# A change to a kernel

A Trainium2 kernel in raw Bass. Each change is traced through the code before it is run; then its result is given, and at the end why.

## The kernel

This version passes the check below. Parts that the changes do not touch are left out, as marked.

~~~python
from contextlib import ExitStack
import concourse.bass as bass
from concourse import mybir
F32 = mybir.dt.float32
U32 = mybir.dt.uint32
ALU = mybir.AluOpType
ACT = mybir.ActivationFunctionType
AX = mybir.AxisListType
P = 128
LN_EPS = 1e-5
ROUND = 12582912.0
TINY = 1e-12
# ... lines 13 to 20 left out
    def sb(self, name, shape, dt=F32):
        return self.ctx.enter_context(self.nc.sbuf_tensor(f"{self.stage}_{name}", shape, dt))
    def ps(self, name, shape, dt=F32):
        return self.ctx.enter_context(self.nc.psum_tensor(f"{self.stage}_{name}", shape, dt))
    def sem(self, name):
        self.sems.append(self.nc.alloc_semaphore(name=f"{self.stage}_{name}"))
        return self.sems[-1]
class Chain:
    def __init__(self, eng, sem, per):
        self.eng, self.sem, self.per, self.n, self.turn = eng, sem, per, 0, 0
    def start(self, turn):
        self.turn, self.n = turn, 0
# ... lines 33 to 41 left out
class Turn:
    def __init__(self, i, parity, half):
        self.i, self.parity, self.half = i, parity, half
    def __add__(self, k):
        p = self.parity + k
        return Turn(self.i + k, p % 2, self.half + p // 2)
    def within(self, n):
        return not isinstance(self.i, int) or 0 <= self.i < n
def turns(eng, body, first, loop_from, loop_to, last):
    for i in range(first, loop_from):
        body(Turn(i, i % 2, i // 2))
    with eng.Fori(0, (loop_to - loop_from) // 2) as j:
        for k in range(2):
            i = loop_from + k
            body(Turn(2 * j + i, i % 2, j + i // 2))
    for i in range(loop_to, last):
        body(Turn(i, i % 2, i // 2))
class Round:
# ... lines 60 to 64 left out
    def half(self, n):
# ... lines 66 to 77 left out
def finish_norm(nc, m, block, keep, s_stats):
    stats, mean, rstd = keep["stats"], keep["mean"], keep["rstd"]
    S, B, _ = stats.shape
# ... lines 81 to 109 left out
class MutualAhead:
# ... lines 111 to 142 left out
        self.s_const = m.sem("constants")
# ... lines 144 to 167 left out
    def constants(self, pool):
        nc, s_const, R, KC = self.nc, self.s_const, self.R, self.KC
        scale = float(self.D) ** -0.5
# ... lines 171 to 211 left out
def linear_attention(nc, io, keep, ahead):
# ... lines 213 to 217 left out
    N = G * S
    y_nat = keep["y"]
    with ExitStack() as ctx:
# ... lines 221 to 247 left out
        s_const = m.sem("constants")
# ... lines 249 to 315 left out
        def _(pe):
# ... lines 317 to 327 left out
            def project(t, chunks):
                u = t.parity
                for n in chunks:
                    if n == 0:
                        pe.wait_ge(s_xT[u], t.half * 16 + 16)
# ... lines 333 to 372 left out
            def turn(t):
                b, nxt = t, t + 1
                at_end = isinstance(t.i, int) and t.i == TURNS - 1
                if b.within(TURNS):
                    values_and_scores(b)
                for half in range(2):
                    if at_end:
                        if half == 0:
                            pe.wait_ge(ahead.s_const, ahead.CONST)
                        ahead.product(0, half)
                    if nxt.within(TURNS):
                        project(nxt, range(half * EC, (half + 1) * EC))
                        if isinstance(nxt.i, int) and nxt.i == 0 and half == 0:
                            products()
                    if b.within(TURNS):
                        sums(b, range(half * 2, half * 2 + 2))
# ... lines 389 to 443 left out
            def turn(t):
                prev, b, nxt = t + -1, t, t + 1
                if b.within(TURNS):
                    chain.start(b.i)
                    store_values(b)
                if prev.within(TURNS):
                    for q in range(G):
                        n = prev.i * G + q
                        nc.vector.bn_stats(at(keep["stats"], n), at(y_nat, n)).then_inc(s_stats, 1)
                for half in range(2):
                    if nxt.within(TURNS):
                        features(nxt, range(half * EC, (half + 1) * EC))
                        if isinstance(nxt.i, int) and nxt.i == 0 and half == 0:
                            dve.wait_ge(s_wvo, 1)
                            nc.vector.tensor_copy(w_vo[:], ps_v[:, 0, :].rearrange("p (c d) -> p c d", c=KC))
                            nc.vector.tensor_copy(b_vo[:], ps_o[0:S, 0, 0:D]).then_inc(s_wvo_sb, 1)
                            dve.wait_ge(s_wvo_sb, 1)
                            dve.sem_inc(s_y, 1)
                    if b.within(TURNS):
                        divide(b, range(half * 2, half * 2 + 2))
                if b.within(TURNS):
                    dve.wait_ge(s_y, b.i * G + (G + 2))
                    dve.sem_inc(s_res_free, 1)
                    chain.end()
            turns(dve, turn, -1, 1, TURNS - 1, TURNS + 1)
        finish_norm(nc, m, block, keep, s_stats)
def mutual_attention(nc, io, keep, ahead):
# ... lines 471 to 473 left out
    NP, N = B // 2, 2 * S
    SCALE = float(D) ** -0.5
# ... lines 476 to 480 left out
    with ExitStack() as ctx:
# ... lines 482 to 505 left out
        gate = m.sb("gate", [P, KC, N])
# ... lines 507 to 554 left out
        s_g = m.sem("gate_logits")
# ... lines 556 to 575 left out
        def _(pool):
            pool.sem_inc(s_mixed, 1)
            def turn(t):
                pool.wait_ge(s_cs_sb, 2 * t.i + 2)
                nc.gpsimd.tensor_tensor(diff[:], cs[:, 0:KC, :], cs[:, KC:2 * KC, :], ALU.subtract).then_inc(s_diff, 1)
                pool.wait_ge(s_gate, t.i + 1)
                pool.wait_ge(s_diff, t.i + 1)
                nc.gpsimd.tensor_tensor(mix[:], gate[:], diff[:], ALU.mult).then_inc(s_mix, 1)
                pool.wait_ge(s_mix, t.i + 1)
                pool.wait_ge(s_out, 2 * t.i + 2)
                nc.gpsimd.tensor_tensor(mixed[:], mix[:], cs[:, KC:2 * KC, :], ALU.add).then_inc(s_mixed, 1)
            turns(pool, turn, 0, 0, NP, NP)
        @block.scalar
        def _(act):
            act.wait_ge(s_mul, 1)
            nc.scalar.copy(a_w[:, 0], banks[:, 0:2, 0:D + 1]).then_inc(s_mul_sb, 1)
            def weights(n, h):
# ... lines 593 to 600 left out
                for c in range(CH):
                    last = nc.scalar.activation(p2[:, c, :], ps_sub[:, c, :], ACT.Exp, bias=nmx2[:, c:c + 1],
                                                scale=SCALE, accum_out=sum2[:, c:c + 1])
                last.then_inc(s_e2, 1)
            def turn(t):
# ... lines 606 to 622 left out
                if t.within(NP):
                    act.wait_ge(s_g, t.i + 1)
                    for c in range(KC):
                        last = nc.scalar.activation(gate_e[:, c, :], ps_gate[:, c, :], ACT.Exp,
                                                    bias=neg_bg[:, c:c + 1], scale=-1.0)
# ... lines 628 to 630 left out
        def _(dve):
            def normalise(t):
                for h in range(2):
                    b = 2 * t.i + h
                    nc.vector.tensor_scalar(xn[:, t.parity, h, :], at(y_nat, b), mean[:, bass.ds(b, 1)],
                                            rstd[:, bass.ds(b, 1)], ALU.subtract, ALU.mult).then_inc(s_xn, 1)
# ... lines 637 to 645 left out
            def first_maximum(n, h):
                i = 2 * n.i + h
                dve.wait_ge(s_s1, i + 1)
                nc.vector.reduce_max(mx1[:], ps_s1[0:S, 0:L], AX.X).then_inc(s_mx1, 1)
# ... lines 650 to 653 left out
                nc.vector.tensor_tensor(nmx1[:], ps_col, whole1[:], ALU.subtract).then_inc(s_mx1, 1)
            def second_maximum(n, h):
                i = 2 * n.i + h
                dve.wait_ge(s_s2, i + 1)
                nc.vector.reduce_max(mx2[:], ps_sub, AX.X).then_inc(s_mx2, 1)
# ... lines 659 to 677 left out
            def turn(t):
                prev, nxt, far = t + -1, t + 1, t + 2
                if prev.within(NP):
# ... lines 681 to 683 left out
                    nc.vector.reciprocal(gate[:], gate_e[:]).then_inc(s_gate, 1)
                if nxt.within(NP):
# ... lines 686 to 691 left out
                    for h in range(2):
                        b = 2 * nxt.i + h
                        nc.vector.tensor_scalar(at(y_nat, b), at(y_nat, b), mean[:, bass.ds(b, 1)],
                                                rstd[:, bass.ds(b, 1)], ALU.subtract, ALU.mult).then_inc(s_xn_kept, 1)
# ... lines 696 to 730 left out
        def _(pe):
# ... lines 732 to 782 left out
            def scores(n, h):
                v = n.parity
                if h == 0:
                    pe.wait_ge(s_u_sb, 2 * n.i + 2)
                    pe.wait_ge(s_ctx[v], 48 * n.half + 48)
# ... lines 788 to 801 left out
            def turn(t):
# ... lines 803 to 831 left out
                if t.within(NP):
# ... lines 833 to 836 left out
                    last.then_inc(s_g, 1)
            turns(pe, turn, -1, 2, NP - 2, NP + 1)
        finish_norm(nc, m, block, keep, s_stats)
def routed_ffn(nc, io, keep):
    B, S, D = io["x"].shape
    E, _, H = io["L0_ffn_w1"].shape
# ... lines 843 to 845 left out
    GROUPS = B // G
# ... lines 847 to 851 left out
    with ExitStack() as ctx:
        m = Names(nc, ctx, "moe")
        ident = m.sb("ident", [P, P])
        before = m.sb("before", [S, S])
# ... lines 856 to 907 left out
        sem = m.sem
        s_w, s_b1, s_const, s_zero = sem("weights"), sem("b1_loaded"), sem("constants"), sem("zeros")
        s_xg, s_xg_out, s_spare = sem("rows_normalised"), [sem(f"rows{v}_stored") for v in range(2)], sem("spare_rows_stored")
        s_T, s_T_sb, s_lgp, s_lg = sem("rows_transposed"), sem("rowsT_stored"), sem("logits_summed"), sem("logits")
        s_topv, s_top, s_topf, s_hot = sem("top_values"), sem("top_numbers"), sem("top_floats"), sem("one_hot")
# ... lines 913 to 974 left out
        def _(pool):
# ... lines 976 to 1031 left out
            def gather(t):
# ... lines 1033 to 1038 left out
                nc.gpsimd.indirect_dma_start(
                    out=xe[:, v, :], out_offset=None, in_=x_rows[:],
                    in_offset=bass.IndirectOffsetOnAxis(ap=place[:, v:v + 1], axis=0)).then_inc(s_xe[v], 16)
            def add(t):
                v = t.parity
                if not isinstance(t.i, int) or t.i > 1:
                    pool.wait_ge(s_added[v], 16 * t.half)
# ... lines 1046 to 1054 left out
            def turn(t):
                if (t + 4).within(E):
                    gather(t + 4)
                if t.within(E):
                    add(t)
            turns(pool, turn, -4, 2, E - 4, E)
        @block.scalar
        def _(act):
# ... lines 1063 to 1073 left out
            def expert(t):
                v = t.parity
                for h in range(2):
# ... lines 1077 to 1079 left out
                    for c in range(HC // 2):
                        k = h * HC // 2 + c
                        last = nc.scalar.activation(hT[:, v, k, :], ps_h[:, v, h, c * CAP:(c + 1) * CAP], ACT.Gelu,
                                                    bias=at(b1, t.i)[:, k:k + 1])
# ... lines 1084 to 1086 left out
        def _(pe):
# ... lines 1088 to 1130 left out
            def rowsT(e):
                v = e.phase % 2
                pe.wait_ge(s_xe[v], 16 * e.half(2) + 16)
# ... lines 1134 to 1163 left out
        def _(dve):
# ... lines 1165 to 1170 left out
            def route(t):
                g, nxt, far = t, t + 1, t + 2
                if far.within(GROUPS):
                    if not isinstance(far.i, int) or far.i > 1:
                        dve.wait_ge(s_xg_out[far.parity], 32 * far.half)
# ... lines 1176 to 1180 left out
                if nxt.within(GROUPS):
# ... lines 1182 to 1194 left out
                    last.then_inc(s_top, 1)
                    dve.wait_ge(s_top, nxt.i + 1)
# ... lines 1197 to 1205 left out
                if g.within(GROUPS):
# ... lines 1207 to 1215 left out
                    nc.vector.tensor_tensor(logit[:], top_v[:, v, :, 0:TOP],
                                            top_v[:, v, :, 0:1].to_broadcast([S, G, TOP]), ALU.subtract).then_inc(s_logit, 1)
# ... lines 1218 to 1236 left out
            def expert(t):
# ... lines 1238 to 1245 left out
                if not isinstance(t.i, int) or t.i > 1:
                    dve.wait_ge(s_added[v], 16 * t.half(2))
# ... lines 1248 to 1278 left out
def causal_heads(nc, io, keep):
    B, S, D = io["x"].shape
    NH = io["L1_attn_m"].shape[0]
# ... lines 1282 to 1287 left out
    HALF = NH // 2
    RING = 4
    SCALE = float(D) ** -0.5
    LOW = -1e30
    y_nat, mean, rstd = keep["y"], keep["mean"], keep["rstd"]
    with ExitStack() as ctx:
# ... lines 1294 to 1298 left out
        bias = m.sb("bias", [S, NH, S])
        in_head = m.sb("in_head", [P, HC])
        parity = m.sb("parity", [P, 2])
# ... lines 1302 to 1327 left out
        sem = m.sem
        s_w, s_const, s_head, s_ones = sem("weights"), sem("constants"), sem("head_masks"), sem("values_preset")
# ... lines 1330 to 1333 left out
        s_s, s_sc, s_mx = sem("scores"), sem("scores_biased"), sem("maxima")
        s_low, s_p = sem("maxima_subtracted"), sem("weights_ready")
        s_t, s_t_sb = sem("weights_transposed"), sem("weightsT_stored")
        s_o, s_raw, s_nat = sem("values_summed"), sem("sums_kept"), sem("sums_transposed")
# ... lines 1338 to 1347 left out
        def _(pool):
# ... lines 1349 to 1359 left out
            for n in range(NH):
                j, c, e = n // PER, n % PER // 2, n % 2
                nc.gpsimd.tensor_scalar(bias[:, n, :], rel[:], by_slot[:, j, c, e:e + 1], None, ALU.mult).then_inc(s_rel, 1)
# ... lines 1363 to 1365 left out
            def turn(t):
                for h in range(2):
                    half = slice(h * HALF, (h + 1) * HALF)
                    pool.wait_ge(s_mx, 2 * t.i + (h + 1))
                    pool.wait_ge(s_p, 2 * t.i + (h + 1))
                    nc.gpsimd.tensor_tensor(low[:, half], sc[:, half], mx[:, half].unsqueeze(2).to_broadcast([S, HALF, S]),
                                            ALU.subtract).then_inc(s_low, 1)
            turns(pool, turn, 0, 0, B, B)
        @block.scalar
        def _(act):
            act.sem_inc(s_p, 2)
            def weightsT(b, h):
                act.wait_ge(s_t, 2 * b.i + (h + 3))
                if h == 0 and (not isinstance(b.i, int) or b.i > 0):
                    act.wait_ge(s_o, b.i)
                nc.scalar.copy(probT[:, h * HALF:(h + 1) * HALF].rearrange("p (a n) s -> p a (n s)", a=2),
                               ps_sc[:, 2 * h:2 * h + 2]).then_inc(s_t_sb, 1)
            def weights(b, h):
                half = slice(h * HALF, (h + 1) * HALF)
                act.wait_ge(s_low, 2 * b.i + (h + 1))
                act.wait_ge(s_t, 2 * b.i + (h + 1))
                nc.scalar.activation(prob[:, half], low[:, half], ACT.Exp).then_inc(s_p, 1)
            def turn(t):
                b, nxt, far = t, t + 1, t + 2
                if nxt.within(B):
                    act.wait_ge(s_v, nxt.i + 1)
                    if not isinstance(nxt.i, int) or nxt.i > 1:
                        act.wait_ge(s_o, nxt.i - 1)
# ... lines 1394 to 1400 left out
                if far.within(B):
                    act.wait_ge(s_k, far.i + 1)
                    for e in range(2):
                        last = nc.scalar.activation(k_par[:, :, e, :], ps_k, ACT.Copy, scale=parity[:, e:e + 1])
# ... lines 1405 to 1415 left out
            turns(act, turn, -2, 0, B - 2, B)
        @block.vector
        def _(dve):
            dve.wait_ge(s_head, 3)
            nc.vector.reduce_sum(parity[:], in_head[:].rearrange("p (j e) -> p e j", e=2), AX.X).then_inc(s_par, 1)
            dve.sem_inc(s_att, 1)
            def biased(b, h):
                half = slice(h * HALF, (h + 1) * HALF)
                dve.wait_ge(s_s, b.i + 1)
                if not isinstance(b.i, int) or b.i > 0:
                    dve.wait_ge(s_low, 2 * b.i + (h - 1))
                nc.vector.scalar_tensor_tensor(
                    out=sc[:, half].rearrange("p (a n) s -> p a (n s)", a=2), in0=ps_sc[:, 2 * h:2 * h + 2], scalar=SCALE,
                    in1=bias[:, half].rearrange("p (a n) s -> p a (n s)", a=2),
                    op0=ALU.mult, op1=ALU.add).then_inc(s_sc, 1)
                dve.wait_ge(s_sc, 2 * b.i + (h + 1))
                nc.vector.reduce_max(mx[:, half], sc[:, half], AX.X).then_inc(s_mx, 1)
            def turn(t):
# ... lines 1434 to 1450 left out
                if far.within(B):
                    if not isinstance(far.i, int) or far.i >= RING:
                        dve.wait_ge(s_sum, far.i - (RING - 1))
                    nc.vector.tensor_scalar(xn[:, far.phase, :], at(y_nat, far.i), mean[:, bass.ds(far.i, 1)],
                                            rstd[:, bass.ds(far.i, 1)], ALU.subtract, ALU.mult).then_inc(s_xn, 1)
# ... lines 1456 to 1458 left out
                if b.within(B):
                    dve.wait_ge(s_o, b.i + 1)
# ... lines 1461 to 1463 left out
        def _(pe):
# ... lines 1465 to 1469 left out
            def scores(b):
# ... lines 1471 to 1481 left out
                last.then_inc(s_s, 1)
# ... lines 1483 to 1492 left out
            def sums(b):
# ... lines 1494 to 1501 left out
                last.then_inc(s_o, 1)
# ... lines 1503 to 1543 left out
def relative_cross(nc, io, keep):
# ... lines 1545 to 1549 left out
    NH = D // HD
# ... lines 1551 to 1562 left out
    GROUPS = NH // QUAD
    TILE = 2 * HD
    SCALE = float(HD) ** -0.5
# ... lines 1566 to 1568 left out
    with ExitStack() as ctx:
# ... lines 1570 to 1584 left out
        parity = m.sb("parity", [P, 2])
# ... lines 1586 to 1615 left out
        sem = m.sem
        s_w, s_const, s_head, s_zero = sem("weights"), sem("constants"), sem("head_masks"), sem("zeros_in_dram")
# ... lines 1618 to 1625 left out
        s_s, s_add, s_neg, s_p = sem("scores"), sem("scores_added"), sem("maxima_negated"), sem("weights_ready")
# ... lines 1627 to 1638 left out
        NUMBER = {what: n for n, (_, what) in enumerate(JOBS)}
# ... lines 1640 to 1643 left out
        def share(n, v, kind):
            return sum(who == kind and v in (None, k % 2) for k, (who, _) in enumerate(JOBS[:n]))
        def before(t, n, v=None):
# ... lines 1647 to 1669 left out
        def _(sp):
# ... lines 1671 to 1691 left out
            def turn(t):
# ... lines 1693 to 1695 left out
                if after.within(B):
# ... lines 1697 to 1699 left out
                    sp.dma_start(ctx_T[:, after.parity], io["ctxT"].rearrange("b (c p) l -> p b c l", p=P)[
                        :, bass.ds(after.i, 1)].rearrange("p b c l -> p (b c) l")).then_inc(s_ctx[after.parity], 16)
                if nxt.within(B):
# ... lines 1703 to 1706 left out
                    sp.dma_start(r_key[:, nxt.parity], bass.AP(r_rows.tensor, r_rows[nxt.parity].offset + (S - 1),
                                                   [[NH * RW - 1, S], [RW, NH], [1, NEAR]])).then_inc(s_rkey[nxt.parity], 16)
                if prev.within(B):
# ... lines 1710 to 1714 left out
                    sp.dma_start(by_dist[:], bass.AP(p_rows.tensor, p_rows[v].offset,
# ... lines 1716 to 1718 left out
                if after.within(B):
                    if not isinstance(after.i, int) or after.i > 1:
                        sp.wait_ge(s_rkey[after.parity], 16 * after.half)
# ... lines 1722 to 1727 left out
            turns(sp, turn, -2, 3, B - 3, B + 1)
        @block.gpsimd
        def _(pool):
# ... lines 1731 to 1746 left out
            def turn(t):
                nxt, prev, after = t + 1, t + -1, t + 2
                if prev.within(B):
                    pool.wait_ge(s_p, GROUPS * prev.i + (GROUPS + 1))
                    if not isinstance(prev.i, int) or prev.i > 0:
                        pool.wait_ge(s_far_sum, prev.i)
                    nc.gpsimd.tensor_tensor(far[:], prob[:, prev.parity, :, 0:FAR],
                                            beyond[:].unsqueeze(1).to_broadcast([S, NH, FAR]), ALU.mult).then_inc(s_far, 1)
                if nxt.within(B):
                    wait_emptied(pool, t + -1, "q")
                    if not isinstance(nxt.i, int) or nxt.i > 1:
                        pool.wait_ge(s_s, PAIRS * (nxt.i - 1))
                    nc.gpsimd.tensor_tensor(q_par[:, nxt.parity].rearrange("p e c s -> p e (c s)"),
                                            qT[:, nxt.parity].rearrange("p c s -> p (c s)").unsqueeze(1).to_broadcast([P, 2, KC * S]),
                                            parity[:].unsqueeze(2).to_broadcast([P, 2, KC * S]), ALU.mult).then_inc(s_qh, 1)
                if after.within(B):
                    wait_emptied(pool, t, "r1")
                    pool.sem_inc(s_took, 1)
                    nc.gpsimd.tensor_copy(r_ext[:, :, 0:LEFT], r_ext[:, :, LEFT:LEFT + 1].to_broadcast([S, NH, LEFT])
                                          ).then_inc(s_rpad, 1)
                    pool.wait_ge(s_xn, after.i + 1)
                    pool.sem_inc(s_took, 1)
                    nc.gpsimd.tensor_tensor(at(y_nat, after.i), xn[:], bo[:], ALU.add).then_inc(s_xb, 1)
            turns(pool, turn, -2, 3, B - 3, B + 1)
        ON_ACT = ("xT", "r0", "r1", "k0", "k1", "d0", "d1")
        @block.scalar
        def _(act):
            act.wait_ge(s_ready, 1)
            act.sem_inc(s_p, 1)
            def empty(t, place):
# ... lines 1777 to 1792 left out
                else:
                    c = int(what[1])
                    nc.scalar.activation(kT[:, b.parity, c, :], bank(what)[:, 0:L], ACT.Identity,
                                         bias=k_bias[:, c:c + 1]).then_inc(s_job_sb[n % 2], 1)
# ... lines 1797 to 1804 left out
            def weights(t, g, k):
# ... lines 1806 to 1811 left out
                for j in range(2 * k, 2 * k + 2):
                    slot = QUAD * g + j
                    last = nc.scalar.activation(prob[:, t.parity, slot, :], ps_s[0:S, j, 0:L], ACT.Exp,
                                                bias=nmx[:, slot:slot + 1])
                if k == 1:
                    last.then_inc(s_p, 1)
            def turn(t):
                for g in range(GROUPS):
                    pt, pg = group(t, g)
                    empty(t, 4 * g)
                    transposed(pt, pg, 0)
                    weights(t, g, 0)
                    empty(t, 4 * g + 1)
                    transposed(pt, pg, 1)
                    weights(t, g, 1)
                    empty(t, 4 * g + 2)
                    transposed(pt, pg, 2)
                    empty(t, 4 * g + 3)
            turns(act, turn, -2, 3, B - 3, B + 1)
        @block.vector
        def _(dve):
# ... lines 1833 to 1839 left out
            tab(nc.vector.reduce_sum(parity[:], in_head[:].rearrange("p (j e) -> p e j", e=2), AX.X))
            tab(nc.vector.tensor_scalar(tab_diff[:], tabT[:, 0:ND], tabT[:, ND:ND + 1], None, ALU.subtract))
# ... lines 1842 to 1847 left out
            tab(nc.vector.tensor_tensor(tab_v[:], tab_v[:], tab_v_last[:], ALU.subtract))
# ... lines 1849 to 1884 left out
            def maxima(t, g, k):
# ... lines 1886 to 1888 left out
                if g == 0 and k == 0:
                    dve.wait_ge(s_rkey[t.parity], 16 * t.half + 16)
                bank = ps_s[0:S, 2 * k:2 * k + 2]
                two = slice(QUAD * g + 2 * k, QUAD * g + 2 * k + 2)
                dve.wait_ge(s_s, n + 1)
# ... lines 1894 to 1896 left out
                nc.vector.tensor_reduce(nmx[:, two], bank[:, :, 0:L], AX.X, ALU.max, negate=True).then_inc(s_neg, 1)
            def normalise(b):
# ... lines 1899 to 1902 left out
                nc.vector.tensor_scalar(xn[:], at(y_nat, b.i), mean[:, bass.ds(b.i, 1)],
                                        rstd[:, bass.ds(b.i, 1)], ALU.subtract, ALU.mult).then_inc(s_xn, 1)
            def turn(t):
                prev = t + -1
                if isinstance(t.i, int) and t.i == -2:
                    normalise(t + 2)
                for g in range(GROUPS):
                    maxima(t, g, 0)
                    maxima(t, g, 1)
                    if g == 1 and prev.within(B):
                        dve.wait_ge(s_pv, GROUPS * prev.i + GROUPS)
                        nc.vector.tensor_copy(raw[:], ps_raw).then_inc(s_att, 1)
                    for k in range(4):
                        if g == GROUPS - 1 and k == 3:
                            normalise(t + 3)
                        empty(t, 4 * g + k)
                    if g == 1 and prev.within(B):
                        dve.wait_ge(s_far, prev.i + 1)
                        dve.wait_ge(s_pdist, 16 * prev.i + 16)
                        nc.vector.reduce_sum(by_dist[:, :, 0], far[:], AX.X).then_inc(s_far_sum, 1)
            turns(dve, turn, -2, 3, B - 3, B + 1)
        @block.tensor
        def _(pe):
# ... lines 1926 to 1928 left out
            def fill(t, place):
# ... lines 1930 to 1949 left out
                elif what in ("k0", "k1"):
                    c = int(what[1])
                    if c == 0:
                        pe.wait_ge(s_ctx[b.parity], 16 * b.half + 16)
# ... lines 1954 to 1984 left out
            def scores(t, g):
# ... lines 1986 to 1991 left out
                for j in range(QUAD):
                    rows = slice(j * TILE, (j + 1) * TILE)
                    last = mm(ps_s[0:S, j, 0:L], q_par[rows, t.parity, g % 2, g // 2, :], kT[rows, t.parity, g // 2, :], 0, 1)
                    if j % 2:
                        last.then_inc(s_s, 1)
# ... lines 1997 to 2022 left out
            def turn(t):
                for g in range(GROUPS):
                    pt, pg = group(t, g)
                    scores(t, g)
                    fill(t, 4 * g)
                    sums(*group_before(t, g))
                    weightsT(pt, pg, 0)
                    fill(t, 4 * g + 1)
                    weightsT(pt, pg, 1)
                    fill(t, 4 * g + 2)
                    weightsT(pt, pg, 2)
                    fill(t, 4 * g + 3)
            turns(pe, turn, -2, 3, B - 3, B + 1)
        finish_norm(nc, m, block, keep, s_stats)
QMAX = 2.0 ** 15 - 1.0
def global_scale(nc, m, block, maxima, n_sem, sem_done, parts, scale, inverse, tag, unit=None):
    top = m.sb(f"{tag}_top", [parts, 1])
    all_top = m.sb(f"{tag}_all_top", [parts, 1])
    s_top, s_all, s_scale, s_inv = (m.sem(f"{tag}_{n}") for n in ("top", "all_top", "scaled", "inverted"))
    @block.vector
    def _(dve):
        dve.wait_ge(sem_done, n_sem)
        nc.vector.reduce_max(top[:], maxima, AX.X).then_inc(s_top, 1)
# ... lines 2046 to 2049 left out
        nc.vector.tensor_scalar(scale, all_top[:], 1.0 / QMAX, TINY, ALU.mult, ALU.max).then_inc(s_scale, 1)
        dve.wait_ge(s_scale, 1)
        nc.vector.reciprocal(inverse, scale).then_inc(s_inv, 1)
# ... lines 2053 to 2057 left out
    def _(pool):
        pool.wait_ge(s_top, 1)
        nc.gpsimd.partition_all_reduce(all_top[:], top[:], parts, bass.bass_isa.ReduceOp.max).then_inc(s_all, 1)
def quantised_ffn(nc, io, keep, out):
    B, S, D = io["x"].shape
    I = io["L1_ffn_w_up"].shape[0]
    BLOCK = 32
    KC, IC = D // P, I // P
    G = 4
    GROUPS = B // G
    N = G * S
    y_nat, mean, rstd = keep["y"], keep["mean"], keep["rstd"]
    up_rows = nc.dram_tensor("ffn_up", (GROUPS, P, IC, N), F32, kind="Internal").ap()
    with ExitStack() as outer:
        o = Names(nc, outer, "ffn")
        ident = o.sb("ident", [P, P])
        w_inT = o.sb("w_inT", [P, 2, KC, I])
# ... lines 2075 to 2080 stand in the diff
        both_scales = scales[:, 10:11]
        with ExitStack() as ctx:
            m = Names(nc, ctx, "ffw")
            w_in = m.sb("w_in", [P, 2, IC, D])
            w_d = m.sb("w_d", [P, KC, I])
            flat = [w_in[:, 0].rearrange("p c d -> p (c d)"), w_in[:, 1].rearrange("p c d -> p (c d)"),
                    w_d[:].rearrange("p c d -> p (c d)")]
            NB = I * D // P // BLOCK
            top = m.sb("top", [P, 3, NB])
# ... lines 2090 to 2095 left out
            s_const, s_q, s_t, s_t_sb = m.sem("constants"), m.sem("quantised"), m.sem("transposed"), m.sem("stored")
            s_wq = m.sem("weights_ready")
            s_shift, s_x, s_top = m.sem("shift"), m.sem("rows_normalised"), m.sem("row_maxima")
# ... lines 2099 to 2111 left out
            def _(dve):
# ... lines 2113 to 2116 left out
                for n in range(3):
# ... lines 2118 to 2120 left out
                    q(nc.vector.tensor_reduce(top[:, n], blocks, AX.X, ALU.max, apply_absolute_value=True))
# ... lines 2122 to 2124 left out
                    q(nc.vector.tensor_scalar(blocks, blocks, ROUND, ROUND, ALU.add, ALU.subtract))
                    nc.vector.tensor_tensor(blocks, blocks, wide(step_), ALU.mult).then_inc(s_wq, 1)
                def largest(t):
                    dve.wait_ge(s_x, t.i * G + G)
                    nc.vector.tensor_reduce(row_top[:, bass.ds(t.i, 1)], y_nat[:, bass.ds(t.i * G, G), :], AX.XY, ALU.max,
                                            apply_absolute_value=True).then_inc(s_top, 1)
                turns(dve, largest, 0, 0, GROUPS, GROUPS)
            def transposes():
                for n in range(2):
                    for k in range(KC):
                        for c0 in range(0, IC, 4):
                            cs = range(c0, min(c0 + 4, IC))
                            yield n, [w_in[:, n, c, k * P:(k + 1) * P] for c in cs], w_inT[:, n, k, c0 * P:(cs[-1] + 1) * P]
                for c in range(0, IC, 2):
# ... lines 2139 to 2141 left out
            def _(pe):
                pe.wait_ge(s_const, 2)
                for i, (n, tiles, _) in enumerate(transposes()):
# ... lines 2145 to 2147 left out
                    for e, tile in enumerate(tiles):
# ... lines 2149 to 2151 left out
            def _(act):
                act.wait_ge(s_shift, 1)
                with act.Fori(0, GROUPS) as g:
                    for q in range(G):
                        b = g * G + q
                        nc.scalar.activation(at(y_nat, b), at(y_nat, b), ACT.Identity, bias=shift[:, bass.ds(b, 1)],
                                             scale=rstd[:, bass.ds(b, 1)]).then_inc(s_x, 1)
                for i, (n, tiles, out) in enumerate(transposes()):
                    act.wait_ge(s_t, i + 1)
                    nc.scalar.copy(out, ps[:, i % 4, 0:len(tiles) * P]).then_inc(s_t_sb, 1)
            global_scale(nc, m, block, row_top[:], GROUPS, s_top, S, x_scale, x_inv, "x")
        with ExitStack() as ctx:
            m = Names(nc, ctx, "ffp")
# ... lines 2165 to 2180 stand in the diff
                    rows = y_nat[:, bass.ds(t.i * G, G), :]
                    if not isinstance(t.i, int) or t.i > 0:
                        dve.wait_ge(s_q, t.i)
                    nc.vector.tensor_scalar(xr[:], rows, x_inv, ROUND, ALU.mult, ALU.add).then_inc(s_r, 1)
                    dve.wait_ge(s_r, t.i + 1)
                    if not isinstance(t.i, int) or t.i > 1:
                        dve.wait_ge(s_t, KC * (t.i - 1))
                    nc.vector.tensor_scalar(xq[:, t.parity], xr[:], ROUND, x_scale, ALU.subtract, ALU.mult).then_inc(s_q, 1)
                def turn(t):
                    if not t.within(GROUPS):
                        quantise(t + 1)
                    if t.within(GROUPS):
                        for n in range(NH):
                            if n == MIDDLE and (t + 1).within(GROUPS):
                                quantise(t + 1)
                            k, c = n // IC, n % IC
# ... lines 2197 to 2203 stand in the diff
                    for c in range(KC):
                        act.wait_ge(s_t, KC * t.i + (c + 1))
                        nc.scalar.copy(xqT[:, t.parity, c, :], ps_x[:, c, 0:N]).then_inc(s_t_sb, 1)
                def turn(t):
                    if not t.within(GROUPS):
                        storeT(t + 1)
                    if t.within(GROUPS):
                        for n in range(NH):
                            if n == MIDDLE + 4 and (t + 1).within(GROUPS):
# ... lines 2213 to 2231 stand in the diff
                    pe.wait_ge(s_q, t.i + 1)
                    if not isinstance(t.i, int) or t.i > 0:
                        pe.wait_ge(s_t_sb, KC * t.i)
                    for c in range(KC):
                        for q in range(G):
                            last = nc.tensor.transpose(ps_x[:, c, q * S:(q + 1) * S], xq[:, t.parity, q, c * P:(c + 1) * P],
                                                       ident[0:S, 0:S])
                        last.then_inc(s_t, 1)
                def turn(t):
                    if not t.within(GROUPS):
                        rowsT(t + 1)
                    if t.within(GROUPS):
                        pe.wait_ge(s_t_sb, KC * t.i + KC)
                        for n in range(NH):
                            if n == MIDDLE + 4 and (t + 1).within(GROUPS):
                                rowsT(t + 1)
                            k, c = n // IC, n % IC
                            if not isinstance(t.i, int) or NH * t.i + n >= 4:
                                pe.wait_ge(s_top, (t.i - 1) * NH + (n + NH - 3))
                            for j in range(KC):
# ... lines 2252 to 2263 stand in the diff
            s_const = m.sem("constants")
            s_r, s_n, s_s, s_sr = (m.sem(n) for n in ("rounded", "whole_numbers", "sigmoids", "sigmoids_rounded"))
            s_g, s_top = m.sem("gated"), m.sem("maxima")
            block = ctx.enter_context(nc.Block())
            ROUND_16 = ROUND / 65536.0
            MOST = 65535.0 / 65536.0
            @block.scalar
# ... lines 2271 to 2289 stand in the diff
                nc.vector.memset(consts[:, 1:2], -ROUND).then_inc(s_const, 1)
                def largest(g):
                    dve.wait_ge(s_g, g + 1)
                    nc.vector.tensor_reduce(tops[:, g:g + 1], gate[:, g], AX.XY, ALU.max, apply_absolute_value=True).then_inc(s_top, 1)
                for g in range(GROUPS):
                    dve.wait_ge(s_s, g + 1)
                    nc.vector.tensor_scalar(sig[:, g % 3], sig[:, g % 3], MOST, ROUND_16, ALU.min, ALU.add).then_inc(s_sr, 1)
# ... lines 2297 to 2346 stand in the diff
        with ExitStack() as ctx:
            m = Names(nc, ctx, "ffd")
            orr = m.sb("rounded", [P, 2, IC, N])
            oq = m.sb("oq", [P, 2, IC, N])
            round_c = m.sb("round_c", [P, 1])
            ps_y = m.ps("ps_y", [P, 4, 512])
            halves = m.sb("halves", [S, G])
            diff = m.sb("diff", [S, G])
            both = m.sb("both", [S, G])
# ... lines 2356 to 2359 left out
            s_const, s_r, s_q, s_y, s_sum, s_stats = (m.sem(n) for n in (
                "constants", "rounded", "quantised", "summed", "rows_added", "stats_ready"))
# ... lines 2362 to 2365 left out
            def _(act):
                act.wait_ge(s_const, 1)
                def turn(t):
                    nxt = t + 1
                    if nxt.within(GROUPS):
                        if not isinstance(nxt.i, int) or nxt.i > 1:
                            act.wait_ge(s_q, nxt.i - 1)
                        nc.scalar.activation(orr[:, nxt.parity], gate[:, bass.ds(nxt.i, 1)].rearrange("p a c n -> p (a c) n"),
                                             ACT.Identity, bias=round_c[:], scale=o_inv).then_inc(s_r, 1)
                    if t.within(GROUPS):
                        v = t.parity
                        act.wait_ge(s_step, 4 * t.i + 4)
                        nc.scalar.activation(inv[:, v], spread[:, v], ACT.Ln, bias=eps[:]).then_inc(s_log, 1)
                        act.wait_ge(s_log, t.i + 1)
                        nc.scalar.activation(inv[:, v], inv[:, v], ACT.Exp, scale=-0.5).then_inc(s_rstd, 1)
                act.wait_ge(s_eps, 1)
                turns(act, turn, -1, 1, GROUPS - 1, GROUPS)
            @block.vector
            def _(dve):
                nc.vector.memset(round_c[:], ROUND).then_inc(s_const, 1)
                nc.vector.memset(eps[:], LN_EPS).then_inc(s_eps, 1)
                def quantise(t):
                    dve.wait_ge(s_r, t.i + 1)
                    if not isinstance(t.i, int) or t.i > 1:
                        dve.wait_ge(s_y, G * (t.i - 1))
                    nc.vector.tensor_scalar(oq[:, t.parity], orr[:, t.parity], ROUND, o_scale,
                                            ALU.subtract, ALU.mult).then_inc(s_q, 1)
                step = Chain(dve, s_step, 4)
                def moments(t):
                    v, of = t.parity, keep["stats"][:, bass.ds(t.i * G, G), :]
# ... lines 2396 to 2399 left out
                    step(nc.vector.tensor_tensor(diff[:], of[:, :, 1], of[:, :, 4], ALU.subtract))
# ... lines 2401 to 2405 left out
                def turn(t):
                    prev, nxt = t + -1, t + 1
                    if nxt.within(GROUPS):
                        quantise(nxt)
                    if prev.within(GROUPS):
                        dve.wait_ge(s_rstd, prev.i + 1)
                        for q in range(G):
                            b = prev.i * G + q
                            nc.vector.tensor_scalar(at(y_nat, b), at(y_nat, b), centre[:, prev.parity, q:q + 1],
                                                    inv[:, prev.parity, q:q + 1],
                                                    ALU.subtract, ALU.mult).then_inc(s_norm, 1)
                    if t.within(GROUPS):
                        for q in range(G):
                            b = t.i * G + q
                            dve.wait_ge(s_y, b + 1)
                            nc.vector.tensor_tensor(at(y_nat, b), at(y_nat, b), ps_y[0:S, q, 0:D], ALU.add).then_inc(s_sum, 1)
                            dve.wait_ge(s_sum, b + 1)
                            nc.vector.bn_stats(at(keep["stats"], b), at(y_nat, b)).then_inc(s_stats, 1)
                        moments(t)
                turns(dve, turn, -1, 1, GROUPS - 1, GROUPS + 1)
            @block.sync
            def _(sp):
                with sp.Fori(0, GROUPS) as g:
                    sp.wait_ge(s_norm, g * G + G)
                    sp.dma_start(out[bass.ds(g * G, G)].rearrange("b s d -> s b d"), y_nat[:, bass.ds(g * G, G), :]).then_inc(s_out, 16)
                sp.wait_ge(s_out, 16 * GROUPS)
            @block.tensor
            def _(pe):
                def turn(t):
                    pe.wait_ge(s_q, t.i + 1)
                    for q in range(G):
                        if not isinstance(t.i, int) or t.i > 0:
                            pe.wait_ge(s_sum, (t.i - 1) * G + (q + 1))
                        for c in range(IC):
                            last = nc.tensor.matmul(ps_y[0:S, q, 0:D], oq[:, t.parity, c, q * S:(q + 1) * S], w_dT[:, c, :],
                                                    start=(c == 0), stop=(c == IC - 1))
                        last.then_inc(s_y, 1)
                turns(pe, turn, 0, 2, GROUPS, GROUPS)
# ... lines 2444 to 2467 left out
def _interpolation(n_in, n_out, chunks):
# ... lines 2469 to 2474 left out
    whole = _np.zeros((n_in, n_out), _np.float32)
    _np.add.at(whole, (low, _np.arange(n_out)), 1 - part)
    _np.add.at(whole, (high, _np.arange(n_out)), part)
# ... lines 2478 to 2480 left out
    for c in range(chunks):
        r = rows if c == chunks - 1 else step
        out[:r, c] = whole[c * step:c * step + r]
# ... lines 2484 to 2509 left out
~~~

## The check

Each version is built for the chip and then run in the instruction-level simulator with its race detector on. The run must end, and the outputs must be finite and agree with the reference within bounds. A version can fail by a data race, a semaphore race, a deadlock, NaN or inf, wrong values, a read of memory that it has not written, or a refusal by the build. The simulator fills memory that was never written with NaN and refuses most reads of bytes that still belong to an earlier tile. The race detector takes semaphore waits and drains, with what follows from them, as order. Queue order serves between TensorE's matmuls and transposes, except in the row-tile case below; on another engine it does not order a compute instruction's write after an earlier compute instruction's read, whatever the distance. It also counts as data races, when nothing orders them, two engines on one PSUM bank and 32-partition quadrant, reads included; two matmuls from different row tiles of one tiling mode into one bank and quadrant; and two Pool instructions in which different Q7 cores both read or both write the same 16 partitions, the cores being counted from each operand's start partition. A wait on an engine's compute instruction covers its earlier compute instructions. Most reads of SBUF or PSUM bytes last written under another tensor's name are refused, padding included.

## Change 1, to the kernel above

~~~diff
--- before.py
+++ after.py
@@ -2075,6 +2075,8 @@
         w_dT = o.sb("w_dT", [P, IC, D])
         scales = o.sb("scales", [P, 12])
         gate = o.sb("gate", [P, GROUPS, IC, N])
+        up = o.sb("up_kept", [P, 3, IC, N])
+        KEPT = range(GROUPS - 3, GROUPS)
         x_scale, x_inv = scales[0:S, 0:1], scales[0:S, 1:2]
         (u_scale, u_inv), (g_scale, g_inv), (a_scale, a_inv), (o_scale, o_inv) = (
             (scales[:, 2 * n:2 * n + 1], scales[:, 2 * n + 1:2 * n + 2]) for n in range(1, 5))
@@ -2165,16 +2167,18 @@
             xr = m.sb("xr", [S, G, D])
             xq = m.sb("xq", [S, 2, G, D])
             xqT = m.sb("xqT", [P, 2, KC, N])
-            up = m.sb("up", [P, 2, IC, N])
             tops = m.sb("tops", [P, 2, GROUPS, IC])
             ps_x = m.ps("ps_x", [P, 2, 512])
             ps_h = m.ps("ps_h", [P, 4, 512])
             s_r, s_q, s_t, s_t_sb = m.sem("rounded"), m.sem("quantised"), m.sem("transposed"), m.sem("xT_stored")
             s_h, s_top, s_h_sb = m.sem("hidden"), m.sem("maxima"), m.sem("hidden_stored")
-            s_up = [m.sem(f"up{v}_in_dram") for v in range(2)]
+            s_up = [m.sem(f"up{v}_in_dram") for v in range(3)]
             block = ctx.enter_context(nc.Block())
             NH = 2 * IC
             MIDDLE = IC // 2
+            def groups(turn, first):
+                for i in range(first, GROUPS):
+                    turn(Turn(i, i % 2, i // 2))
             @block.vector
             def _(dve):
                 def quantise(t):
@@ -2197,7 +2201,7 @@
                             dve.wait_ge(s_h_sb, NH * t.i + (n + 1))
                             nc.vector.tensor_reduce(at(tops[:, k], t.i)[:, c:c + 1], ps_h[:, n % 4, 0:N], AX.X, ALU.max,
                                                     apply_absolute_value=True).then_inc(s_top, 1)
-                turns(dve, turn, -1, 1, GROUPS - 1, GROUPS)
+                groups(turn, -1)
             @block.scalar
             def _(act):
                 def storeT(t):
@@ -2213,19 +2217,19 @@
                                 storeT(t + 1)
                             k, c = n // IC, n % IC
                             act.wait_ge(s_h, NH * t.i + (n + 1))
-                            if n == 0 and (not isinstance(t.i, int) or t.i > 1):
-                                act.wait_ge(s_up[t.parity], 16 * t.half)
-                            out = up[:, t.parity, c, :] if k == 0 else gate[:, bass.ds(t.i, 1), c, :].rearrange("p a n -> p (a n)")
+                            if n == 0 and t.i > 2:
+                                act.wait_ge(s_up[t.i % 3], 16 * (t.i // 3))
+                            out = up[:, t.i % 3, c, :] if k == 0 else gate[:, bass.ds(t.i, 1), c, :].rearrange("p a n -> p (a n)")
                             nc.scalar.copy(out, ps_h[:, n % 4, 0:N]).then_inc(s_h_sb, 1)
-                turns(act, turn, -1, 1, GROUPS - 1, GROUPS)
+                groups(turn, -1)
             @block.sync
             def _(sp):
-                def turn(t):
-                    sp.wait_ge(s_h_sb, NH * t.i + IC)
-                    sp.dma_start(up_rows[bass.ds(t.i, 1)].rearrange("g p c n -> p (g c) n"), up[:, t.parity]).then_inc(s_up[t.parity], 16)
-                turns(sp, turn, 0, 0, GROUPS, GROUPS)
-                for v in range(2):
-                    sp.wait_ge(s_up[v], 16 * GROUPS // 2)
+                for t in range(GROUPS):
+                    if t not in KEPT:
+                        sp.wait_ge(s_h_sb, NH * t + IC)
+                        sp.dma_start(up_rows[t], up[:, t % 3]).then_inc(s_up[t % 3], 16)
+                for v in range(3):
+                    sp.wait_ge(s_up[v], 16 * len([t for t in range(GROUPS) if t not in KEPT and t % 3 == v]))
             @block.tensor
             def _(pe):
                 def rowsT(t):
@@ -2252,12 +2256,11 @@
                                 last = nc.tensor.matmul(ps_h[:, n % 4, 0:N], w_inT[:, k, j, c * P:(c + 1) * P],
                                                         xqT[:, t.parity, j, :], start=(j == 0), stop=(j == KC - 1))
                             last.then_inc(s_h, 1)
-                turns(pe, turn, -1, 1, GROUPS - 1, GROUPS)
+                groups(turn, -1)
             global_scale(nc, m, block, tops[:, 0].rearrange("p g c -> p (g c)"), NH * GROUPS, s_top, P, u_scale, u_inv, "u")
             global_scale(nc, m, block, tops[:, 1].rearrange("p g c -> p (g c)"), NH * GROUPS, s_top, P, g_scale, g_inv, "g")
         with ExitStack() as ctx:
             m = Names(nc, ctx, "ffs")
-            whole = m.sb("whole", [P, 3, IC, N])
             sig = m.sb("sig", [P, 3, IC, N])
             tops = m.sb("tops", [P, GROUPS])
             consts = m.sb("consts", [P, 2])
@@ -2271,19 +2274,17 @@
             def _(act):
                 act.wait_ge(s_const, 2)
                 def rounded(g):
-                    if g > 2:
-                        act.wait_ge(s_g, g - 2)
-                    nc.scalar.activation(whole[:, g % 3], gate[:, g], ACT.Identity, bias=consts[:, 0:1], scale=g_inv).then_inc(s_r, 1)
+                    nc.scalar.activation(gate[:, g], gate[:, g], ACT.Identity, bias=consts[:, 0:1], scale=g_inv).then_inc(s_r, 1)
                 rounded(0)
                 for g in range(GROUPS):
                     act.wait_ge(s_r, g + 1)
-                    nc.scalar.activation(whole[:, g % 3], whole[:, g % 3], ACT.Identity, bias=consts[:, 1:2]).then_inc(s_n, 1)
+                    nc.scalar.activation(gate[:, g], gate[:, g], ACT.Identity, bias=consts[:, 1:2]).then_inc(s_n, 1)
                     if g + 1 < GROUPS:
                         rounded(g + 1)
                     act.wait_ge(s_n, g + 1)
                     if g > 2:
                         act.wait_ge(s_g, g - 2)
-                    nc.scalar.activation(sig[:, g % 3], whole[:, g % 3], ACT.Sigmoid, scale=g_scale).then_inc(s_s, 1)
+                    nc.scalar.activation(sig[:, g % 3], gate[:, g], ACT.Sigmoid, scale=g_scale).then_inc(s_s, 1)
             @block.vector
             def _(dve):
                 nc.vector.memset(consts[:, 0:1], ROUND).then_inc(s_const, 1)
@@ -2297,50 +2298,56 @@
                     if g:
                         largest(g - 1)
                     dve.wait_ge(s_sr, g + 1)
-                    nc.vector.scalar_tensor_tensor(out=gate[:, g], in0=sig[:, g % 3], scalar=ROUND_16, in1=whole[:, g % 3],
+                    nc.vector.scalar_tensor_tensor(out=gate[:, g], in0=sig[:, g % 3], scalar=ROUND_16, in1=gate[:, g],
                                                    op0=ALU.subtract, op1=ALU.mult).then_inc(s_g, 1)
                 largest(GROUPS - 1)
             global_scale(nc, m, block, tops[:], GROUPS, s_top, P, a_scale, a_inv, "a", unit=g_scale)
         with ExitStack() as ctx:
             m = Names(nc, ctx, "ffo")
-            up = m.sb("up", [P, 3, IC, N])
-            gr = m.sb("gr", [P, 3, IC, N])
             tops = m.sb("tops", [P, GROUPS])
-            round_c = m.sb("round_c", [P, 1])
+            consts = m.sb("consts", [P, 2])
             s_const, s_ur, s_gr, s_uq, s_o, s_top = (m.sem(n) for n in (
                 "constants", "up_rounded", "gate_rounded", "up_whole", "multiplied", "maxima"))
             s_up = [m.sem(f"up{g}_loaded") for g in range(GROUPS)]
             block = ctx.enter_context(nc.Block())
+            ORDER = list(KEPT) + [g for g in range(GROUPS) if g not in KEPT]
+            HOME = [g % 3 for g in KEPT]
             @block.sync
             def _(sp):
-                for g in range(GROUPS):
-                    if g > 2:
-                        sp.wait_ge(s_o, g - 2)
-                    sp.dma_start(up[:, g % 3], up_rows[g]).then_inc(s_up[g], 16)
+                for n in range(len(KEPT), GROUPS):
+                    sp.wait_ge(s_o, n - 2)
+                    sp.dma_start(up[:, HOME[n % 3]], up_rows[ORDER[n]]).then_inc(s_up[n], 16)
             @block.scalar
             def _(act):
-                act.wait_ge(s_const, 2)
-                for g in range(GROUPS):
-                    if g > 2:
-                        act.wait_ge(s_o, g - 2)
-                    nc.scalar.activation(gr[:, g % 3], gate[:, g], ACT.Identity, bias=round_c[:], scale=a_inv).then_inc(s_gr, 1)
-                    act.wait_ge(s_up[g], 16)
-                    nc.scalar.activation(up[:, g % 3], up[:, g % 3], ACT.Identity, bias=round_c[:], scale=u_inv).then_inc(s_ur, 1)
+                act.wait_ge(s_const, 3)
+                for n, g in enumerate(ORDER):
+                    mine = up[:, HOME[n % 3]]
+                    nc.scalar.activation(gate[:, g], gate[:, g], ACT.Identity, bias=consts[:, 0:1], scale=a_inv).then_inc(s_gr, 1)
+                    if n >= len(KEPT):
+                        act.wait_ge(s_up[n], 16)
+                    nc.scalar.activation(mine, mine, ACT.Identity, bias=consts[:, 0:1], scale=u_inv).then_inc(s_ur, 1)
+                    if n % 2:
+                        act.wait_ge(s_ur, n + 1)
+                        nc.scalar.activation(mine, mine, ACT.Identity, bias=consts[:, 1:2]).then_inc(s_uq, 1)
             @block.vector
             def _(dve):
-                nc.vector.memset(round_c[:], ROUND).then_inc(s_const, 1)
+                nc.vector.memset(consts[:, 0:1], ROUND).then_inc(s_const, 1)
+                nc.vector.memset(consts[:, 1:2], -ROUND).then_inc(s_const, 1)
                 nc.vector.tensor_tensor(both_scales, a_scale, u_scale, ALU.mult).then_inc(s_const, 1)
-                def largest(g):
-                    dve.wait_ge(s_o, g + 1)
-                    nc.vector.tensor_reduce(tops[:, g:g + 1], gate[:, g], AX.XY, ALU.max, apply_absolute_value=True).then_inc(s_top, 1)
-                for g in range(GROUPS):
-                    dve.wait_ge(s_ur, g + 1)
-                    nc.vector.tensor_scalar(up[:, g % 3], up[:, g % 3], ROUND, None, ALU.subtract).then_inc(s_uq, 1)
-                    if g:
-                        largest(g - 1)
-                    dve.wait_ge(s_gr, g + 1)
-                    dve.wait_ge(s_uq, g + 1)
-                    nc.vector.scalar_tensor_tensor(out=gate[:, g], in0=gr[:, g % 3], scalar=ROUND, in1=up[:, g % 3],
+                def largest(n):
+                    dve.wait_ge(s_o, n + 1)
+                    nc.vector.tensor_reduce(tops[:, n:n + 1], gate[:, ORDER[n]], AX.XY, ALU.max,
+                                            apply_absolute_value=True).then_inc(s_top, 1)
+                for n, g in enumerate(ORDER):
+                    mine = up[:, HOME[n % 3]]
+                    if n % 2 == 0:
+                        dve.wait_ge(s_ur, n + 1)
+                        nc.vector.tensor_scalar(mine, mine, ROUND, None, ALU.subtract).then_inc(s_uq, 1)
+                    if n:
+                        largest(n - 1)
+                    dve.wait_ge(s_gr, n + 1)
+                    dve.wait_ge(s_uq, n + 1)
+                    nc.vector.scalar_tensor_tensor(out=gate[:, g], in0=gate[:, g], scalar=ROUND, in1=mine,
                                                    op0=ALU.subtract, op1=ALU.mult).then_inc(s_o, 1)
                 largest(GROUPS - 1)
             global_scale(nc, m, block, tops[:], GROUPS, s_top, P, o_scale, o_inv, "o", unit=both_scales)
~~~

### Trace

Step 1. The hunks, in order.
- Outer names: new `up` = `o.sb("up_kept", [P, 3, IC, N])` and `KEPT = range(GROUPS - 3, GROUPS)`.
- Block "ffp": its own two-slot `up` goes, `s_up` grows from two semaphores to three, and `groups(turn, first)` replaces `turns` on DVE, ACT and PE by a plain unrolled loop. ACT writes `up[:, t.i % 3, c, :]` and waits on `s_up[t.i % 3]`. SP stores only groups outside KEPT.
- Block "ffs": `whole` goes, and the rounded gate is kept in `gate[:, g]` in place. ACT's wait on `s_g` before rounding goes.
- Block "ffo": its `up` and `gr` go, and `round_c` becomes `consts` with two columns. Groups run in `ORDER` with slots `HOME[n % 3]`. The subtraction of ROUND is shared: ACT for odd n, DVE for even n, both counting `s_uq`.

Step 2. Turn arithmetic in "ffp". `groups(turn, -1)` starts with `Turn(-1, 1, -1)`. `t + 1` has p = 2, so it is `Turn(0, 0, 0)`, which is right. Every `t.i` is now an int, so `t.i > 2` and `t.i % 3` are legal. At t = -1, `within(GROUPS)` is false and only `quantise`, `storeT` and `rowsT` run, as the printed `if not t.within(GROUPS)` says. The waits in those helpers count by t.i and do not depend on which loop calls them.

Step 3. Is a slot of `up` overwritten before it has been stored? At t = 3, n = 0, ACT waits `s_up[0]` >= 16, that is, the store of group 0. At t = 7 it waits `s_up[1]` >= 32, that is, groups 1 and 4. The earlier user t - 3 of any slot is below GROUPS - 3, so it is never in KEPT and its store exists. Each semaphore carries one slot's DMAs. The next store on the slot waits for `s_h_sb` of a later group, which comes after ACT's wait on the earlier store, so two DMAs are never in flight on one of these semaphores. The last group GROUPS - 1 waits for group GROUPS - 4, the last one stored. This closes on `act.wait_ge(s_up[t.i % 3], 16 * (t.i // 3))`.

Step 4. SP's source and end. `sp.wait_ge(s_h_sb, NH * t + IC)` covers the IC copies of up for group t. `up_rows[t]` is [P, IC, N] and so is `up[:, t % 3]`. The closing waits count 16 for each stored group of each residue, which matches the issues. The rows are therefore in DRAM before the block ends.

Step 5. Space. `up_kept` adds 3·IC·N·4 bytes per partition to every block, while "ffp" loses two slots, "ffs" three and "ffo" six. "ffw" and "ffd" only gain. The values of IC, N and GROUPS are not printed, so no total can be formed.

Step 6. "ffs" in place. For g = 0, ACT writes `gate[:, 0]` and increments `s_r`. It waits `s_r` >= 1, subtracts ROUND in place (`s_n`), rounds g = 1 in other bytes, waits `s_n` >= 1 and runs the sigmoid, which increments `s_s`. DVE waits `s_s` >= 1. That wait covers ACT's earlier instructions, so both the writes to `gate[:, 0]` and the sigmoid's read of it are complete. DVE then overwrites `gate[:, 0]` with in1 and out on the same elements.

Is the removed `s_g` wait in `rounded` needed? It guarded a three-slot ring, while `gate[:, g]` has a slot per group and is not touched by DVE before `s_s` of that g. The wait for the `sig` slot, `act.wait_ge(s_g, g - 2)`, stays. `largest(g - 1)` waits `s_g` >= g. No fault appears in this block.

Step 7. "ffo", constants and operands. DVE raises `s_const` to 3, and ACT waits for 3. `bias=consts[:, 1:2]` is a [P, 1] SBUF operand holding -ROUND, so the Identity ACTIVATE gives x - ROUND exactly. The kept groups' bytes were written under the same name `up_kept` in "ffp". With KEPT = GROUPS-3, GROUPS-2, GROUPS-1, `HOME[n]` is the slot where each lies.

Step 8. "ffo", reloads. At n = 3, SP waits `s_o` >= 1, the product of n = 0, and reloads `HOME[0]`. Each load has its own semaphore `s_up[n]`. ACT waits `s_up[n]` >= 16 for n >= 3. For n = 0, 1, 2 ACT waits for no load at all.

Step 9. "ffo", `s_uq`. Who increments it? For even n, DVE does: `nc.vector.tensor_scalar(mine, mine, ROUND, None, ALU.subtract).then_inc(s_uq, 1)`. For odd n, ACT does: `nc.scalar.activation(mine, mine, ACT.Identity, bias=consts[:, 1:2]).then_inc(s_uq, 1)`. The reader is DVE: `dve.wait_ge(s_uq, n + 1)`.

First trips by hand.
- ACT n = 0: gate (`s_gr` = 1), up (`s_ur` = 1).
- ACT n = 1: gate (`s_gr` = 2), up (`s_ur` = 2), wait `s_ur` >= 2, subtract, `s_uq` += 1.
- DVE n = 0: wait `s_ur` >= 1, tensor_scalar, `s_uq` += 1, wait `s_gr` >= 1, wait `s_uq` >= 1, product.

Does anything make ACT's n = 1 increment follow DVE's n = 0 increment? Between `act.wait_ge(s_const, 3)` and that activation, ACT waits only on its own `s_ur`. It has no wait on `s_o` or on `s_uq`, and n = 1 < len(KEPT) skips the load wait. So nothing does. The value 1 can come from ACT's n = 1 while DVE's tensor_scalar on `HOME[0]` is unfinished.

Step 10. What follows from that. DVE's product of n = 0 reads `up[:, HOME[0]]`, which the preceding DVE instruction writes. The Trainium skill's Vector engine page says that back-to-back same-engine instructions do not make a read after a write safe without a semaphore. The only semaphore here is `s_uq` >= 1, which ACT can meet alone, so the read would lose its order as well.

Would typical timing hide it? ACT has three more activations to run before its increment against one tensor_scalar on DVE, so DVE's would normally land first. The check, however, asks for order, and none exists.

Step 11. Middle trip. At n = 2 DVE waits `s_uq` >= 3. By then DVE's n = 0 and ACT's n = 1 have counted, and the third increment may be DVE's n = 2 or ACT's n = 3. ACT's n = 3 needs `s_up[3]` = 16, which needs `s_o` >= 1 only, so it is not ordered after DVE's n = 2 either. The same pair recurs at every even n that has an odd successor.

Odd n is looser in appearance only: for n = 1 DVE wants 2. With both increments in, ACT's part is complete because ACT's increments come in order.

Step 12. Remaining places. `tops[:, n:n + 1]` takes the groups in ORDER and the maximum does not depend on order. `gate[:, g]` is rounded in place by ACT and consumed after `s_gr` >= n + 1. No circular wait shows: ACT's n = 3 needs the load, the load needs `s_o` = 1, and that needs ACT's n = 0 and DVE alone.

Step 13. Weighing. The earlier blocks close, so the first fault met is in "ffo": one semaphore counted by two engines without order between the increments, while the wait for n + 1 takes them as alternating. It holds in the order graph on every schedule. Its consequence, an unordered read of `mine`, is a data race that follows from the same cause and is the second candidate. Values would probably come out right if nothing checked. The forecast is a semaphore race on `s_uq`.

Verdict before the run: it fails with a semaphore race (chance of passing: 5 in 100).

### Result

The version failed with a semaphore race.

~~~text
SemaphoreRace: Activation (I-11211) increments semaphore 103:ffo_up_whole from 1 to 2 and is not ordered after DVE (I-11244)'s wait for it >= 1, which can be met by DVE (I-11241) (incremented it to 1) and also by this update: on hardware the wait may pass after either.
~~~

## Trying a fix

Step 9 found this. Semaphore 103, `ffo_up_whole`, is `s_uq`: DVE I-11241 is the n = 0 subtraction, Activation I-11211 the n = 1 one, DVE I-11244 the wait for 1. Each engine needs its own count; the shared work then stays.

~~~diff
--- before.py
+++ after.py
@@ -2310,4 +2310,5 @@
                 "constants", "up_rounded", "gate_rounded", "up_whole", "multiplied", "maxima"))
             s_up = [m.sem(f"up{g}_loaded") for g in range(GROUPS)]
+            s_uq_odd = m.sem("up_whole_odd")
             block = ctx.enter_context(nc.Block())
             ORDER = list(KEPT) + [g for g in range(GROUPS) if g not in KEPT]
@@ -2329,5 +2330,5 @@
                     if n % 2:
                         act.wait_ge(s_ur, n + 1)
-                        nc.scalar.activation(mine, mine, ACT.Identity, bias=consts[:, 1:2]).then_inc(s_uq, 1)
+                        nc.scalar.activation(mine, mine, ACT.Identity, bias=consts[:, 1:2]).then_inc(s_uq_odd, 1)
             @block.vector
             def _(dve):
@@ -2347,5 +2348,5 @@
                         largest(n - 1)
                     dve.wait_ge(s_gr, n + 1)
-                    dve.wait_ge(s_uq, n + 1)
+                    dve.wait_ge(s_uq_odd if n % 2 else s_uq, n // 2 + 1)
                     nc.vector.scalar_tensor_tensor(out=gate[:, g], in0=gate[:, g], scalar=ROUND, in1=mine,
                                                    op0=ALU.subtract, op1=ALU.mult).then_inc(s_o, 1)
~~~

Even n reads DVE's count and odd n ACT's, each at n // 2 + 1: n = 0 and 1 ask for 1, n = 2 and 3 for 2. Each semaphore then has one incrementing engine, and the product follows the subtraction of its own slot. Reloads still wait for `s_o`. The cost is one more semaphore. The main risk is a fault in the later part of "ffo" or in "ffd", which the stop hid; the printed waits there close. Chance of passing: 90 in 100.

The patched version passed the check.

The run confirms that one count per engine removes the semaphore race, and that "ffo" and "ffd" show no further fault under the check; it was not run on a chip. The patch cures the fault. The subtraction stays shared between ACT and DVE, no wait is added, and the cost is one semaphore. The three edits were tested only together. The printed code shows no other place to mend.

## Why change 1 failed

The rule that decides is the one on a wait for at least a count: an increment that the wait did not count is safe when it is ordered after the wait, or after the increments that the wait counted. ACT's odd subtraction was ordered after neither. Before the change DVE alone raised `s_uq`, so its counts came in one engine's order.

A chip can be harmed: if ACT's increment lands first, nothing orders the product's read of `mine` after DVE's write, and the Trainium skill's Vector engine page reports stale reads in consecutive DVE instructions without a semaphore. On usual timing DVE would probably count first (not run).

The trace in hindsight. Step 9 decided it, by listing both incrementers and looking for a wait that holds ACT's n = 1 back; step 11 carried it to n = 2 and n = 3.

Step 10's data race on `mine` is not in the message; in the patched version only DVE raises `s_uq`, so its wait for an even n covers the write. The patched version keeps the in-place gate, the slot ring and the reloads, so steps 3, 6, 8 and 12 are borne out for the check. Step 5 left space open for unprinted IC, N and GROUPS; the failing version was built and reached the simulator, and the patched one fits too. Step 10's timing remark is an estimate, not run on a chip.

To carry over. When work counted on one semaphore is split between two engines, ask for each wait whether the other engine's later increment can supply the value early; if nothing orders it after the wait or after the increments counted, add such an order or give each engine its own semaphore and count.
